# A change to a kernel

A Trainium2 kernel in raw Bass. Each change is traced through the code before it is run; then its result is given, and at the end why.

## The inputs

From the reference program:

~~~python
kernel_name = 'mk_vit_tower_d2_tok_img1024_r4_e839d7'
~~~

The reference program's inputs, by name, type and shape:

~~~text
x: float32 [16, 3, 96, 96]
L0_tok_ln1_w: float32 [768]
L0_tok_ln1_b: float32 [768]
L0_tok_lin_w: float32 [768, 256]
L0_tok_lin_b: float32 [256]
L0_tok_ln2_w: float32 [256]
L0_tok_ln2_b: float32 [256]
L0_tok_pos_embedding: float32 [1, 37, 256]
L0_tok_cls_token: float32 [1, 1, 256]
L0_attn_Wq: float32 [256, 256]
L0_attn_bq: float32 [256]
L0_attn_Wkv: float32 [32, 256]
L0_attn_bkv: float32 [32]
L0_attn_Wo: float32 [256, 256]
L0_attn_bo: float32 [256]
L0_ffn_gate_w: float32 [256, 8]
L0_ffn_gate_bias: float32 [8]
L0_ffn_w_gate: float32 [8, 256, 128]
L0_ffn_w_up: float32 [8, 256, 128]
L0_ffn_w_down: float32 [8, 128, 256]
L0_ffn_sw_gate: float32 [256, 256]
L0_ffn_sw_up: float32 [256, 256]
L0_ffn_sw_down: float32 [256, 256]
L1_attn_Wq: float32 [256, 256]
L1_attn_bq: float32 [256]
L1_attn_Wk: float32 [256, 256]
L1_attn_Wv: float32 [256, 256]
L1_attn_bv: float32 [256]
L1_attn_Wo: float32 [256, 256]
L1_attn_bo: float32 [256]
L1_attn_lna_w: float32 [256]
L1_attn_lnc_w: float32 [16]
L1_attn_lnd_w: float32 [16]
L1_attn_Wlq: float32 [16, 16]
L1_attn_blq: float32 [16]
L1_attn_Wlk: float32 [16, 16]
L1_attn_blk: float32 [16]
L1_attn_Wlv: float32 [16, 16]
L1_attn_blv: float32 [16]
L1_attn_temp: float32 []
L1_attn_threshold: float32 []
L1_attn_factor: float32 []
L1_ffn_w_gate: float32 [768, 256]
L1_ffn_w_up: float32 [768, 256]
L1_ffn_w_down: float32 [256, 768]
~~~

## The kernel

This version passes the check below. Parts that the changes do not touch are left out, as marked.

~~~python
from contextlib import ExitStack
import concourse.bass as bass
from concourse import mybir
F32 = mybir.dt.float32
ALU = mybir.AluOpType
ACT = mybir.ActivationFunctionType
AX = mybir.AxisListType
P = 128
B = 16
NG = 6
T = NG * NG + 1
PS = 16
NC = 3
D = 256
KD = D // P
HD = 16
NH = 8
NT = B * T
TT = 5
LAST = NT - (TT - 1) * P
NP = TT * P
CB = B // 2
CH = CB * T
KW = NH * T
G3 = 3 * T
QROWS = 4 * 2 * NH * T + 48
RT = 5
SLOTS = CB + 1
R = 2 * NH * T
NE = 8
EI = 128
NX = NE + 2
FI = 768
FC = FI // P
FN = FC * NT
UC = [(c, min(c + 512, FN)) for c in range(0, FN, 512)]
PARTS = [(c, min(c + 1024, FN)) for c in range(0, FN, 1024)]
SIG_STEPS = 65536.0
I32, U16 = mybir.dt.int32, mybir.dt.uint16
BLK = 32
NB = D // BLK
EPS = 1e-5
SM = HD ** -0.5
MAGIC = 1.5 * 2.0 ** 23
QA = 32767.0
QWT = 7.0
TINY = 1e-12
HP = NT // 2
TF = 2 * NH
CF = B * TF
DEQUANTISE = [()] + [tuple((k // 5, k % 5) for k in range(5 * e // 3, 5 * (e + 1) // 3)) for e in range(9)] + [()]
KSCALE = HD ** -0.25
POOL_HEADS = (2, 5, 5)
N_CONSTS = 1
N_COLS = 3 + 4 + 3
N_SMALL_W = 3 + 3 + 1
N_ATTN_W = 6 + 1 + 1
PK = 2 * NC
PV = NC * PS * PS
DA = D + 1 + NG
POOL_WINDOWS = 4
DVE_CHUNKS = 4
TR = T + 2
def fills():
    def channel(c):
        f.extend((("xp", 2 * c + half, g), "act") for g in range(2) for half in range(2))
    f = [(("ad", t), "act") for t in range(TT)]
    f.append((("ln",), "act"))
    channel(0)
    f.append((("cs",), "act"))
    f.append((("mr",), "act"))
    f.append((("cr",), "dve"))
    channel(1)
    channel(2)
    f.extend((("y", t), "dve") for t in range(2))
    f.append((("rt",), "rates"))
    f.extend((("y", t), "dve") for t in (2, 4))
    f.append((("wl",), "dve"))
    f.append((("wn",), "dve"))
    f.append((("bl",), "dve"))
    f.append((("bq",), "act"))
    f.extend((("wT", n), "act") for n in ("q0", "o0"))
    f.append((("wkvT",), "act"))
    f.extend((("pw", n), "act") for n in range(2))
    for i in range(3):
        f.append((("xT", 0, i), "act"))
    f.append((("k0",), "dve"))
    for g in range(6):
        f.append((("q0", g), "act" if g % 2 else "dve"))
    for u in range(2):
        f.extend((("S", u, j), "dve") for j in range(4))
        if not u:
            f.append((("v0",), "dve"))
    for u in range(2):
        f.extend((("PT", u, t), "act" if u == 0 or t % 2 == 0 else "dve") for t in range(RT))
        if u:
            f.append((("wo", 0, 0), "dve"))
        f.extend((("PV", u, g), "act") for g in range(2))
    f.extend((("wo", 0, j), "dve") for j in range(1, 3))
    f.extend((("wc", n), "act") for n in ("q", 1, 2, 3))
    for i in range(3):
        f.append((("xT", 1, i), "act"))
    f.extend((("lg", c), "act") for c in range(2))
    f.append((("lgT",), "act"))
    for e in range(NX + 1):
        if e < NX:
            for c in range(2):
                f.append((("g", e, c), "act"))
                f.append((("u", e, c), "dve"))
        if 1 <= e <= NE or e == NX:
            for i in range(3):
                f.append((("d", min(e - 1, NE), i), "dve"))
    f.extend((("fw", n), "dve" if n % 2 else "act") for n in range(6))
    f.extend((("wT", n), "act") for n in ("v1", "o1"))
    f.append((("cst",), "act"))
    for i in range(3):
        f.append((("xT", 2, i), "dve" if i == 1 else "act"))
    us = range(2)
    f.extend((("nc", "k", 1, u), "act") for u in us)
    for u in us:
        f.append((("nc", "q", 1, u), "dve"))
        f.append((("nv", 1, u), "act"))
    f.extend((("nc", "k", 2, u), "act") for u in us)
    f.extend((("vt", u), "act") for u in us)
    for a in (1, 2, 3):
        f.append((("fS", a, 0), "dve"))
        f.append((("fV", a), "act"))
        f.append((("fS", a, 1), "dve"))
        if a == 1:
            f.extend((("vr", 0, j), "dve") for j in range(4))
            f.extend((("vr", 1, j), "act" if j < 2 else "dve") for j in range(4))
        else:
            f.extend((("out", a - 1, u), "act") for u in us)
        f.extend((("fPT", a, u), "act") for u in us)
        if a == 1:
            f.extend((("nv", 2, u), "act") for u in us)
        if a == 1:
            f.append((("nc", "k", 3, 0), "act"))
        if a == 3:
            f.append((("df",), "dve"))
        f.extend((("O", a, u), "dve") for u in us)
        if a == 1:
            f.append((("nc", "k", 3, 1), "act"))
        f.extend((("OT", a, u), "dve") for u in us)
        if a < 3:
            f.extend((("nc", "q", a + 1, u), "dve") for u in us)
        if a == 1:
            f.extend((("nv", 3, u), "act") for u in us)
    f.extend((("out", 3, u), "dve") for u in us)
    for i in range(3):
        f.append((("wo", 1, i), "dve"))
    f.extend((("fw", n), "act") for n in range(6, 9))
    for i in range(3):
        f.append((("xT", 3, i), "dve" if i == 1 else "act"))
    f.extend((("ga", o, c), "act") for o in range(FC) for c in range(2))
    f.append((("mx", 1), "dve"))
    f.extend((("up", c), "act") for c in range(len(UC)))
    f.extend((("mx", n), "dve") for n in (2, 3, 4))
    f.extend((("dn", t), "dve") for t in range(TT))
    return f
FILLS = fills()
FILL = {key: n for n, (key, _) in enumerate(FILLS)}
assert len(FILL) == len(FILLS)
NTH = {}
for _who in ("act", "dve", "rates"):
    for _n, _key in enumerate(k for k, w in FILLS if w == _who):
# ... lines 167 to 171 left out
def build(nc, i, out):
    with ExitStack() as ctx:
# ... lines 174 to 180 left out
        BIG = XI + PK * NT + 3 * KD * NE * EI
# ... lines 182 to 191 left out
        patT = cut(big, PK * NT).rearrange("p (k t) -> p k t", k=PK)
        patT_bt = patT.rearrange("p k (b t) -> p k b t", t=T)
# ... lines 194 to 202 left out
        assert at[0] <= XI + PK * NT
# ... lines 204 to 217 left out
        assert PK * D == FC * D and 2 * VX + FC * D >= at[0] - 2 * FC * D
        lin_w = fraw[2].rearrange("p (k n) -> p k n", k=PK)
# ... lines 220 to 348 left out
        image_of_ready = sem("image_of_ready")
# ... lines 350 to 352 left out
        weights_centred = sem("weights_centred")
        weights_centred_pool = sem("weights_centred_pool")
# ... lines 355 to 393 left out
        def filled(eng, key):
            eng.wait_ge(bank_filled, FILL[key] + 1)
        def emptied(eng, key):
            who, nth = NTH[key]
            eng.wait_ge(emptied_by[who], nth)
        def bank_of(key):
            return banks[FILL[key] % 8]
        def take(eng, key):
            filled(eng, key)
            return bank_of(key)
# ... lines 404 to 409 left out
        def _(sp):
# ... lines 411 to 413 left out
            for c in range(NC):
                sp.dma_start(imv[0:96, c, :], im[c]).then_inc(images_in[c], 16)
                if c == 0:
                    for n in range(NC):
                        sp.dma_start(lin_w[:, 2 * n:2 * n + 2, :], lw[n]).then_inc(patch_w_in, 16)
# ... lines 419 to 462 left out
        def _(pool):
# ... lines 464 to 498 left out
            pool.tensor_copy(image_of[:, 0:NT].rearrange("p (b t) -> p b t", t=T)[:, :, 1:T].rearrange("p b (g w) -> p b g w", g=NG),
                             ident[0:96, 0:96].rearrange("p (b g) -> p b g", b=B).unsqueeze(3).to_broadcast([96, B, NG, NG])
                             ).then_inc(image_of_ready, 1)
# ... lines 502 to 509 left out
            for k in range(DVE_CHUNKS, PK):
                v = lin_w[:, k, :]
                link(pool.tensor_scalar(v, v, ln_cols[:, k // 2, 0, k % 2:k % 2 + 1], 1.0, ALU.mult, ALU.mult))
                pool.tensor_tensor(v, v, mean_row, ALU.subtract).then_inc(weights_centred_pool, 1)
# ... lines 514 to 571 left out
        def _(act):
# ... lines 573 to 599 left out
            def channel(c):
                for g in range(2):
                    for k in (2 * c, 2 * c + 1):
                        b = take(act, ("xp", k, g))
# ... lines 604 to 863 left out
        def _(dve):
# ... lines 865 to 923 left out
            def centred_weights(k):
                dve.scalar_tensor_tensor(out=lin_w[:, k, :], in0=lin_w[:, k, :], scalar=ln_cols[:, k // 2, 0, k % 2:k % 2 + 1],
                                         in1=mean_row, op0=ALU.mult, op1=ALU.subtract).then_inc(weights_centred, 1)
# ... lines 927 to 930 left out
            for k in range(DVE_CHUNKS):
# ... lines 932 to 960 left out
            def embedded(j):
                n, ts = (P if j < 2 else LAST), tiles_of(j)
                for t in ts:
                    key = ("y", t if j == 0 else 2 * j)
                    b = take(dve, key)
                    ins = dve.scalar_tensor_tensor(out=h[0:n, t, :], in0=b[0:n, (t - key[1]) * D:(t - key[1] + 1) * D],
# ... lines 967 to 969 left out
                emptied(dve, key)
# ... lines 971 to 1223 left out
            def keys_normed(u):
                dve.wait_ge(keys_rooted, u + 1)
                b = bank_of(("nc", "k", 1, u))
# ... lines 1227 to 1370 left out
            maximum(1, 2 * FC)
            link(scale_from(1, scale(0)))
            for lo, hi in PARTS:
                if hi > (FC - 1) * NT:
                    emptied(dve, ("ga", FC - 1, 1))
                dve.tensor_scalar(gate_int[:, lo:hi], gate[:, lo:hi], qs[:, 1, 1:2], None, ALU.mult).then_inc(gate_on_grid, 1)
            link(dve.tensor_scalar(qs[:, 5, 0:1], scale(1), 1.0 / SIG_STEPS, None, ALU.mult))
            unit_over_range(3, qs[:, 5, 0:1])
            up_maximum(0)
            def gated(n):
                lo, hi = PARTS[n]
                dve.wait_ge(sig_done, n + 1)
                return dve.tensor_tensor(sig[:, lo:hi], sig_int[:, lo:hi], gate_int[:, lo:hi], ALU.mult)
            def part_of(buf, n):
                lo, hi = PARTS[n]
                return buf[:, lo:hi]
            made = mark(gated(0))
            up_maximum(1)
            after(made)
            part_maximum(0, part_of(sig, 0))
            up_maximum(2)
            made = mark(gated(1))
            up_maximum(3)
            after(made)
            part_maximum(1, part_of(sig, 1))
            made = mark(gated(2))
            up_maximum(4)
            after(made)
            part_maximum(2, part_of(sig, 2))
            made = mark(gated(3))
            up_maximum(5)
            link(up_maximum(6))
            dve.tensor_reduce(mx[:, 2:3], up_part[:, 0:len(UC)], AX.X, ALU.max).then_inc(mx_ready, 1)
            after(made)
            link(part_maximum(3, part_of(sig, 3)))
            maximum(3, len(PARTS))
            scale_from(2, scale(0)).then_inc(up_scaled, 1)
            dve.wait_ge(up_scaled, 1)
            scale_from(3, qs[:, 5, 0:1]).then_inc(silu_scaled, 1)
            dve.wait_ge(silu_scaled, 1)
            def multiplied(n):
                emptied(dve, ("up", min(2 * n + 1, len(UC) - 1)))
                return dve.tensor_tensor(part_of(gate, n), part_of(silu_int, n), part_of(up_int, n), ALU.mult)
            dve.tensor_tensor(qs[:, 5, 1:2], scale(3), scale(2), ALU.mult)
            grid = mark(dve.tensor_scalar(part_of(silu_int, 0), part_of(sig, 0), qs[:, 3, 1:2], None, ALU.mult))
            for n in range(len(PARTS)):
                if n == 0:
                    after(grid)
                else:
                    dve.wait_ge(silu_on_grid, n)
                made = mark(multiplied(n))
                if n == 0:
                    unit_over_range(4, qs[:, 5, 1:2])
                else:
                    ins = part_maximum(n - 1, part_of(gate, n - 1))
                after(made)
            link(part_maximum(len(PARTS) - 1, part_of(gate, len(PARTS) - 1)))
            maximum(4, len(PARTS))
            link(scale_from(4, qs[:, 5, 1:2]))
            pieces = [(0, FC // 2, 0), (FC // 2, FC, 0)] + [(0, FC, t) for t in range(1, TT)]
            pieces = [gate.rearrange("p (o t) -> p o t", o=FC)[:, lo:hi, t * P:min((t + 1) * P, NT)] for lo, hi, t in pieces]
            made = mark(on_grid(pieces[0], 4))
            for n, v in enumerate(pieces):
                of_this = made
                if n + 1 < len(pieces):
                    made = mark(on_grid(pieces[n + 1], 4))
                after(of_this)
                integers(v).then_inc(o_ready, 1)
            for t in range(TT):
                n = rows_of(t)
                b = take(dve, ("dn", t))
                empty(dve.scalar_tensor_tensor(out=h[0:n, t, :], in0=b[0:n, 0:D], scalar=qs[0:n, 4, 0:1], in1=h[0:n, t, :],
                                               op0=ALU.mult, op1=ALU.add))
        @block.tensor
        def _(pe):
            at_fill = [0]
            def fill(key):
                n = FILL[key]
                assert n == at_fill[0], key
                at_fill[0] += 1
# ... lines 1451 to 1456 stand in the diff
                for _ in range(n):
                    pe.matmul(b[:, 0:P], ones[:, :], ident[:, :], start=True, stop=True)
            def product(out_, pairs):
                for n, (a_, b_) in enumerate(pairs):
                    ins = pe.matmul(out_, a_, b_, start=(n == 0), stop=(n == len(pairs) - 1))
                return ins
            pe.wait_ge(consts_ready, N_CONSTS)
            for t in range(TT):
                b = fill(("ad", t))
                if t == 0:
                    keep_awake(b, 4)
                    pe.wait_ge(table_ready, 1)
                    pe.wait_ge(pos_in, 64)
                full(product(b[:, 0:DA], [(token_all[:, t * P:(t + 1) * P], table)]))
            b = fill(("ln",))
            pe.wait_ge(ln_in, 32)
            by_channel = ln_rows.rearrange("p (m c) -> p c m", c=NC)
            for c in range(NC):
                ins = pe.transpose(b[:, 4 * c:4 * c + 4], by_channel[:, c, :], ident[0:4, 0:4])
            full(ins)
            def channel(c):
                for g in range(2):
                    pe.wait_ge(windows_pool, POOL_WINDOWS * c + (POOL_WINDOWS if g else 3))
                    if g:
                        pe.wait_ge(windows_act, c + 1)
                    for half in range(2):
                        b = fill(("xp", 2 * c + half, g))
                        for w in range(3):
                            ins = pe.transpose(b[:, 96 * w:96 * w + 96], patches[c][:, 3 * g + w, half * P:(half + 1) * P],
                                               ident[0:96, 0:96])
                        full(ins)
            channel(0)
            b = fill(("cs",))
            emptied(pe, ("ln",))
            pe.wait_ge(patch_w_in, 16 * NC)
            full(product(b[0:2, 0:D], [(ln_cols[:, k // 2, :, k % 2], lin_w[:, k, :]) for k in range(PK)]))
            emptied(pe, ("cs",))
            for v, key in enumerate((("mr",), ("cr",))):
# ... lines 1495 to 1501 stand in the diff
                mats = ((0, cc_), (1, cc_), (2, ci))
                w8 = [wl8[:, n, :, :].rearrange("p h d -> p (h d)") for n in range(3)]
                b = fill(("wl",))
                pe.wait_ge(wl8_ready, 1)
                for m, (n, c_) in enumerate(mats):
                    product(b[:, m * P:(m + 1) * P], [(w8[n], c_)])
                full(product(b[:, 3 * P:4 * P], [(ci, w8[1])]))
                b = fill(("wn",))
                full(product(b[:, 0:P], [(ci, w8[2])]))
                b = fill(("bl",))
                for m, (n, c_) in enumerate((*mats, (1, ci))):
                    ins = product(b[:, m:m + 1], [(c_, blr[:, n:n + 1])])
# ... lines 1514 to 1538 stand in the diff
                ins = product(b[:, t * NG:(t + 1) * NG], [(image_of[:, t * P:(t + 1) * P], rstd[0:96, 0:NG])])
            full(ins)
            embedding((2, 3))
            embedding((4,))
            small_matrices()
            pe.wait_ge(attn_w_in, 16 * N_ATTN_W)
            def attn_weight(n):
                b = fill(("wT", n))
                for k in range(KD):
                    for o in range(KD):
                        ins = pe.transpose(b[:, k * D + o * P:k * D + (o + 1) * P], raw[n][:, o, k * P:(k + 1) * P], ident[:, :])
                full(ins)
            attn_weight("q0")
            attn_weight("o0")
            b = fill(("wkvT",))
            for k in range(KD):
                ins = pe.transpose(b[:, 2 * HD * k:2 * HD * (k + 1)], raw_kv[0:2 * HD, k * P:(k + 1) * P], ident[0:2 * HD, 0:2 * HD])
            full(ins)
            q_, k_, v_, nk, nv = range(5)
            emptied(pe, ("bl",))
            for n in range(2):
                if n:
                    emptied(pe, ("pw", 0))
                b = fill(("pw", n))
                for m, (left, right) in enumerate(((nk, KEY_POWER[n]), (nv, (OWN, TWICE)[n]), (nv, (q_, INTO_Q[0])[n]))):
                    ins = product(b[:, m * P:(m + 1) * P], [(wlT[:, left, :], wlT[:, right, :])])
                full(ins)
            def composed_weights(n, name, m):
                b = fill(("wc", n))
                for k in range(KD):
                    for o in range(KD):
                        ins = product(b[:, k * D + o * P:k * D + (o + 1) * P],
                                      [(raw[name][:, o, k * P:(k + 1) * P], wlT[:, m, :])])
                full(ins)
            def turn(n, ready, awake=0):
                for j in range(3):
                    b = fill(("xT", n, j))
                    if j == 0:
                        keep_awake(b, awake)
                    for t in range(2 * j, min(2 * j + 2, TT)):
                        pe.wait_ge(xn_ready, (ready - 1) * TT + t + 1)
                        for k in range(KD):
                            at_ = (t % 2) * D + k * P
                            ins = pe.transpose(b[:, at_:at_ + P], xn[:, t, k * P:(k + 1) * P], ident[:, :])
                    if (n, j) == (3, 2):
                        pe.wait_ge(mx_ready, 1)
                        ins = pe.transpose(b[:, D:D + P], mx[:, 0:1].to_broadcast([P, P]), ident[:, :])
                    full(ins)
            def columns(key, w, cols_, ready=None):
                b = fill(key)
                if ready is not None:
                    if ready == 2:
                        keep_awake(b, 8)
                    pe.wait_ge(x_integers, ready)
                n = cols_.stop - cols_.start
                full(product(b[:, 0:n], [(w(k), xT[:, k, cols_]) for k in range(KD)]))
            turn(0, 1, awake=2)
            emptied(pe, ("wkvT",))
            emptied(pe, ("xT", 0, 2))
            xq = xT[:, :, 0:NT].rearrange("p k (u c) -> p k u c", u=2)
            def by_quadrant(b, at_, w, m=2 * HD):
                for k in range(KD):
                    for j in range(4):
                        ins = pe.matmul(b[32 * j:32 * j + m, at_:at_ + 4 * T].rearrange("p (u c) -> p u c", u=2),
                                        w(k), xq[:, k, :, 2 * j * T:2 * (j + 1) * T],
                                        start=(k == 0), stop=(k == KD - 1))
                return ins
            b = fill(("k0",))
            full(by_quadrant(b, 0, lambda k: wkvT[:, k, :, :].rearrange("p n d -> p (n d)")))
            for g in range(6):
                b = fill(("q0", g))
                for x in range(min(3, 2 * NH - 3 * g)):
                    n = 3 * g + x
                    m = min(2 * HD, D - n * HD)
                    ins = by_quadrant(b, x * 4 * T, lambda k: wT["q0"][:, k, n * HD:n * HD + m], m)
                full(ins)
            def values_of_tokens():
                b = fill(("v0",))
                for u in range(2):
                    for g in range(3):
# ... lines 1619 to 1623 left out
            def attention_scores(u):
                bs_ = [fill(("S", u, j)) for j in range(4)]
                for t in range(RT):
                    for s in range(2):
                        for j in range(4):
                            rows = slice(32 * j, 32 * j + HD)
                            row = (2 * u + s) * R + t * P
                            ins = pe.matmul(bs_[j][:, (2 * t + s) * T:(2 * t + s + 1) * T],
# ... lines 1632 to 1757 left out
            def projection(key, w):
                u = key[-1]
                b = fill(key)
# ... lines 1761 to 1934 left out
~~~

## The check

Each version is built for the chip and then run in the instruction-level simulator with its race detector on. The run must end, and the outputs must be finite and agree with the reference within bounds. A version can fail by a data race, a semaphore race, a deadlock, NaN or inf, wrong values, a read of memory that it has not written, or a refusal by the build. The simulator fills memory that was never written with NaN and refuses most reads of bytes that still belong to an earlier tile. The race detector takes semaphore waits and drains, with what follows from them, as order. Queue order serves between TensorE's matmuls and transposes, except in the row-tile case below; on another engine it does not order a compute instruction's write after an earlier compute instruction's read, whatever the distance. It also counts as data races, when nothing orders them, two engines on one PSUM bank and 32-partition quadrant, reads included; two matmuls from different row tiles of one tiling mode into one bank and quadrant; and two Pool instructions in which different Q7 cores both read or both write the same 16 partitions, the cores being counted from each operand's start partition. A wait on an engine's compute instruction covers its earlier compute instructions. Most reads of SBUF or PSUM bytes last written under another tensor's name are refused, padding included.

## Change 1, to the kernel above

~~~diff
--- before.py
+++ after.py
@@ -1451,6 +1451,9 @@
                 if n >= 8:
                     emptied(pe, FILLS[n - 8][0])
                 return banks[n % 8]
+            def opened(key):
+                emptied(pe, FILLS[FILL[key] - 8][0])
+                return bank_of(key)
             def full(ins):
                 ins.then_inc(bank_filled, 1)
             def keep_awake(b, n):
@@ -1495,7 +1498,26 @@
                 b = fill(key)
                 full(product(b[:, 0:D], [(ident[0:2, v:v + 1].to_broadcast([2, P]), col_sums)]))
             channel(1)
+            first_banks = [opened(("y", t)) for t in range(2)]
+            def embedding_of_first(ks):
+                for k in ks:
+                    if k < DVE_CHUNKS:
+                        pe.wait_ge(weights_centred, k + 1)
+                    else:
+                        pe.wait_ge(weights_centred_pool, k + 1 - DVE_CHUNKS)
+                    for g in range(2):
+                        emptied(pe, ("xp", k, g))
+                    for t in range(2):
+                        ins = pe.matmul(first_banks[t][:, 0:D], patT[:, k, t * P:(t + 1) * P], lin_w[:, k, :],
+                                        start=(k == 0), stop=(k == PK - 1))
+                        if k == PK - 1:
+                            full(ins)
+            pe.wait_ge(image_of_ready, 1)
+            embedding_of_first(range(2))
             channel(2)
+            for t in range(2):
+                fill(("y", t))
+            embedding_of_first(range(2, PK))
             def small_matrices():
                 ci = rep_i.rearrange("p h d -> p (h d)")
                 cc_ = rep_c.rearrange("p h d -> p (h d)")
@@ -1514,25 +1536,12 @@
                 full(ins)
                 b = fill(("bq",))
                 full(product(b[:, 0:2 * NH], [(bq8.rearrange("p n d -> p (n d)"), ident[0:2 * NH, 0:2 * NH])]))
-            bs_ = [fill(("y", t)) for t in range(2)]
-            for k in range(PK):
-                if k < DVE_CHUNKS:
-                    pe.wait_ge(weights_centred, k + 1)
-                else:
-                    pe.wait_ge(weights_centred_pool, k + 1 - DVE_CHUNKS)
-                for g in range(2):
-                    emptied(pe, ("xp", k, g))
-                for t in range(2):
-                    ins = pe.matmul(bs_[t][:, 0:D], patT[:, k, t * P:(t + 1) * P], lin_w[:, k, :], start=(k == 0), stop=(k == PK - 1))
-                    if k == PK - 1:
-                        full(ins)
             def embedding(ts):
                 b = fill(("y", ts[0]))
                 for t in ts:
                     rows = P if t < TT - 1 else LAST
                     ins = product(b[0:rows, (t % 2) * D:(t % 2 + 1) * D], [(patT[:, k, t * P:t * P + rows], lin_w[:, k, :]) for k in range(PK)])
                 full(ins)
-            pe.wait_ge(image_of_ready, 1)
             b = fill(("rt",))
             pe.wait_ge(rstd_ready, 1)
             for t in range(TT):
~~~

### Trace

1. The hunks, in order.
 - Hunk 1 adds `opened(key)`: a wait on the fill eight places earlier, returning the bank without advancing `at_fill`.
 - Hunk 2, after `channel(1)`: opens the banks of `("y", 0)` and `("y", 1)`, defines `embedding_of_first`, waits `image_of_ready`, and multiplies chunks 0 and 1. `channel(2)` follows, then two `fill` calls and chunks 2 to 5. It touches `patT`, `lin_w`, two PSUM banks, `weights_centred`, `weights_centred_pool`, `bank_filled` and the emptied semaphores.
 - Hunk 3 removes the old six-chunk loop after `small_matrices` is defined, and the `image_of_ready` wait before `fill(("rt",))`.

2. Fill numbers from `fills()`: `ad` 0 to 4, `ln` 5. Channel 0 runs `("xp",0,0)` 6, `("xp",1,0)` 7, `("xp",0,1)` 8, `("xp",1,1)` 9. Then `cs` 10, `mr` 11, `cr` 12. Channel 1 is `("xp",2,0)` 13, `("xp",3,0)` 14, `("xp",2,1)` 15, `("xp",3,1)` 16. Channel 2 is 17 to 20. `("y",0)` is 21, `("y",1)` 22, `rt` 23.

3. Does `opened` return the right banks? 21 % 8 = 5 and 22 % 8 = 6. The previous users are fills 13 and 14, which are `("xp",2,0)` and `("xp",3,0)`. `emptied(pe, FILLS[FILL[key] - 8][0])` waits for exactly these, both emptied by act. PE has already issued both with `full` inside `channel(1)`, so the wait does not depend on later PE work. The ACT read of those banks is ordered before the new matmul writes.

4. Can `channel(2)` overwrite an open bank? Fills 17, 18, 19, 20 use banks 1, 2, 3, 4, while banks 5 and 6 hold the partial sums. By the Trainium skill's PSUM page, a matmul with the first flag clears written-bits in its own 2 KiB bank and written quadrants only. A transpose into bank 1 to 4 therefore leaves bits in 5 and 6 set. The matmul at k=2, with `start=(k == 0)` false, adds to the sum of k=0 and k=1. The bank contents survive the interruption.

5. Is the fill assertion still satisfied? After `channel(1)` `at_fill` is 17, and `opened` leaves it alone. `channel(2)` brings it to 21. The two `fill(("y", t))` calls match 21 and 22, and `rt` then matches 23. Their repeated waits on fills 13 and 14 are already met.

6. `bank_filled` count. Before the early chunks it can reach 17, from fills 0 to 16. Chunks 0 and 1 call no `full`, since `k == PK - 1` means k=5. `channel(2)` raises it to 21. At k=5, t=0 gives 22 and t=1 gives 23. DVE's `take(dve, ("y", 0))` waits for 22 and `("y", 1)` for 23. Matmuls complete in program order according to the skill's TensorE page, so neither wait can pass on a partial sum. ACT waiting for `("xp",4,0)` at 18 still gets the increment of its own transpose group. No wait meets a foreign increment.

7. First trip, k=0: `weights_centred` >= 1, then `emptied` for `("xp",0,0)` and `("xp",0,1)`. Matmuls read `patT[:, 0, 0:128]` and `patT[:, 0, 128:256]` with `lin_w[:, 0, :]`, `start` true. k=1: `weights_centred` >= 2, emptied fills 7 and 9, the same columns of chunk 1. After `channel(2)`, k=2 waits 3 and fills 13 and 15, and k=3 waits 4 and fills 14 and 16. k=4 waits `weights_centred_pool` 1 and fills 17 and 19. k=5 waits 2 and fills 18 and 20, and closes. Each chunk occurs once per bank, with all the waits the removed loop had.

8. Do the early reads meet unfinished writes? ACT copies channel 2 during or after them, into chunks 4 and 5 of `patT`, disjoint from 0 and 1. DVE's `centred_weights(2)` and `(3)` and the Pool loop write other chunks of `lin_w`. The read chunk is covered by its own increment.

9. What of the class-token columns of `patT`, such as columns 0, 37 and 74, which the patch copies may not fill? Their writer is in left-out lines. The early reads lose the order that `channel(2)` used to add: `windows_pool` >= 12 and `windows_act` >= 3. In its place `pe.wait_ge(image_of_ready, 1)` covers every Pool instruction up to the image map copy. `weights_centred` covers DVE work before the centring, and the emptied wait covers ACT work before the copy. A Pool fill placed later than that copy could be exposed; the visible tail is the centring of chunks 4 and 5. No printed line shows an uncovered writer.

10. Can the waits before `channel(2)` form a cycle? PE needs `image_of_ready` 1 and `weights_centred` 2. The printed Pool copy reads `ident` and writes `image_of`. It precedes Pool's centring, which the old loop waited for before closing `y`, so it never depended on `y`. Whether it waits for a channel 2 transpose stands in left-out lines; its printed operands give no reason to. `centred_weights` needs `lin_w`, and `ln_cols` and `mean_row`, made from fills 5, 10 and 11, all issued earlier. The first DVE-emptied fill is `cr` (12) and the next is `("y",0)`, so DVE has no channel 2 bank to consume. ACT empties 13 and 14 before channel 2 in fill order. The printed dependencies contain no cycle.

11. Do the remaining readers keep the removed wait? `rt` multiplies `image_of` with `rstd` after `embedding_of_first` and `embedding((2, 3))` order. The `image_of_ready` wait is earlier in the same PE stream and still covers it, and `pe.wait_ge(rstd_ready, 1)` remains. `embedding((2, 3))` and `embedding((4,))` come after all six chunk waits, so `patT` and `lin_w` are complete for them.

12. PSUM conflicts and operands: bank 5 or 6 is touched by PE alone from opening until `bank_filled` 22 or 23. While chunks 0 and 1 run, ACT may read banks 7 and 0 (fills 15 and 16). Outputs are `[128, 256]` fp32, 1024 bytes in one 2 KiB bank. The operands are the slices the removed loop used, with K=128 and M=128, so no new row tile arises.

13. Weighing: banks, counts, accumulation and fill order close on printed lines. The riskiest new access is the early read of `patT[:, k, t * P:(t + 1) * P]` before `channel(2)`. `pe.wait_ge(image_of_ready, 1)` with `emptied(pe, ("xp", k, g))` closes it. The residual risk is a hidden Pool or DVE wait on channel 2, which would be a deadlock. The forecast is a pass.

Verdict before the run: it passes the check (chance of passing: 87 in 100).

### Result

The version passed the check.

## Why change 1 passed

A near version deadlocked:

~~~text
DeadlockException: Deadlock detected!
simulate(): machine quiescent with 22 timeline(s) still parked — deadlock:
  core 0 I-175: parked on SemWait { wait: SyncWait { sync_type: semaphore, id: 157, ant_name: Some("temps_ready"), wait_mode: sem_ge_imm, wait_value: Some(1), wait_reg: None }, receive_overhead_ns: 35 }
  core 0 I-1802: parked on SemWait { wait: SyncWait { sync_type: semaphore, id: 101, ant_name: Some("act_emptied"), wait_mode: sem_ge_imm, wait_value: Some(19), wait_reg: None }, receive_overhead_ns: 29 }
[cut]
~~~

From that version to this one:

~~~diff
--- before.py
+++ after.py
@@ -72,6 +72,6 @@
     f.append((("cr",), "dve"))
     channel(1)
+    channel(2)
     f.extend((("y", t), "dve") for t in range(2))
-    channel(2)
     f.append((("rt",), "rates"))
     f.extend((("y", t), "dve") for t in (2, 4))
@@ -1452,4 +1452,7 @@
                     emptied(pe, FILLS[n - 8][0])
                 return banks[n % 8]
+            def opened(key):
+                emptied(pe, FILLS[FILL[key] - 8][0])
+                return bank_of(key)
             def full(ins):
                 ins.then_inc(bank_filled, 1)
@@ -1496,5 +1499,5 @@
                 full(product(b[:, 0:D], [(ident[0:2, v:v + 1].to_broadcast([2, P]), col_sums)]))
             channel(1)
-            first_banks = [fill(("y", t)) for t in range(2)]
+            first_banks = [opened(("y", t)) for t in range(2)]
             def embedding_of_first(ks):
                 for k in ks:
@@ -1513,4 +1516,6 @@
             embedding_of_first(range(2))
             channel(2)
+            for t in range(2):
+                fill(("y", t))
             embedding_of_first(range(2, PK))
             def small_matrices():
~~~

It holds because the early matmuls start before the `y` banks take their place in the fill count. `filled` waits on the single counter `bank_filled` for `FILL[key] + 1`, so `full` must be issued in fill order. That rule comes from the code.

Here `opened` waits for fills 13 and 14 to be emptied and does not advance `at_fill`. Channel 2 keeps fills 17 to 20, and `fill(("y", t))` follows as 21 and 22, closed at k=5.

The near version listed `y` as fills 17 and 18 before channel 2 (19 to 22), yet still gave their `full` only at k=5. Channel 2's four increments brought `bank_filled` from 17 to 21. ACT's waits for channel 2 were 20, 21, 22 and 23, so the third, for `("xp", 4, 1)`, was never met. PE needed that bank emptied at k=4. It is ACT's nineteenth, matching the message's `act_emptied` wait of 19. I-1802 is likely that PE wait. The `temps_ready` entry cannot be placed from the printed lines.

The partial sums survive channel 2 because its transposes use banks 1 to 4, and the skill's PSUM page confines the clearing of written-bits to the bank written.

On a chip. No chip run of this version is shown, and a pass in the simulator leaves that open.

The trace in hindsight. The forecast was right. Step 6 decided it, with steps 2 and 5: `full` for `y` comes after channel 2 and the waits are 18 to 21, then 22 and 23. Steps 3 and 4 close the banks.

Step 8 is false in "ACT copies channel 2 during or after them": PE issues those transposes after chunks 0 and 1 and matmuls complete in order, so the copies come only after. Step 11 is false in "after `embedding_of_first` and `embedding((2, 3))` order": `rt` is filled before `embedding((2, 3))`.

Steps 9 and 10 rested partly on left-out lines, namely who writes the class-token columns of `patT`, and what Pool and DVE wait on. The pass settles both for the simulator only.

To carry over. When accumulation into a bank is opened early across other fills that share one ordered counter, recount each `full` against the `FILL[key] + 1` its reader waits for, and check that the fills between use other banks.
